# A change to a kernel

A Trainium2 kernel in Tile for eight cores. Each change is traced through the code before it is run; then its result is given, and at the end why.

## The inputs

From the reference program:

~~~python
kernel_name = 'mk_prb_d1_jaxref_r8_b4c78d'
~~~

The reference program's inputs, by name, type and shape, before any split over the cores:

~~~text
L0_attn_x: bfloat16 [1, 1024, 512]
L0_attn_in_proj_w: bfloat16 [18560, 512]
L0_attn_conv_w: bfloat16 [10240, 1, 4]
L0_attn_conv_b: bfloat16 [10240]
L0_attn_dt_bias: bfloat16 [128]
L0_attn_A_log: bfloat16 [128]
L0_attn_D: bfloat16 [128]
L0_attn_norm_w: bfloat16 [8192]
L0_attn_out_proj_w: bfloat16 [512, 8192]
L0_ffn_base_W: bfloat16 [512, 512]
L0_ffn_router_W: bfloat16 [8, 512]
L0_ffn_lora_A: bfloat16 [8, 512, 16]
L0_ffn_lora_B: bfloat16 [8, 16, 512]
~~~

## The kernel

This version passes the check below.

~~~python
from concourse import mybir
import concourse.bass as bass
from concourse.kernels.custom_comms.mesh import tile_mesh_einops_device, tile_mesh_allgather_device
BF = mybir.dt.bfloat16
F32 = mybir.dt.float32
AF = mybir.ActivationFunctionType
OP = mybir.AluOpType
AX = mybir.AxisListType
GRP = [list(range(8))]
EPS = 1e-5
NB, TB = 4, 256
NZ = 8
NBIG = 11
NWARM = 13
def input_shard_spec():
    ax = ("core_a", "core_b", "hbm")
    return {
        "L0_attn_dt_bias": (ax,),
        "L0_attn_A_log": (ax,),
        "L0_attn_D": (ax,),
        "L0_attn_norm_w": (ax,),
        "L0_attn_out_proj_w": (None, ax),
        "L0_ffn_base_W": (ax, None),
        "L0_ffn_lora_B": (None, None, ax),
    }
def kernel(tc, ins, outs):
    nc = tc.nc
    out = outs[0]
    x = ins["L0_attn_x"]
    W = ins["L0_attn_in_proj_w"]
    pid = nc.sync.partition_id()
    pg = nc.gpsimd.partition_id()
    with (
        tc.sbuf_pool(name="cst", bufs=1) as cst,
        tc.sbuf_pool(name="wk", bufs=2) as wk,
        tc.psum_pool(name="pm", bufs=2) as pm,
        tc.psum_pool(name="pd", bufs=2) as pd,
        tc.tile_pool(name="dr", bufs=1, space=bass.MemoryType.DRAM) as dr,
    ):
        def mmps(dtype=F32, n=512):
            return pm.tile([128, n], dtype, tag="mm", name="mm")
        def big():
            return wk.tile([128, 2590], BF, tag="big", name="big", bufs=NBIG)
        x_sb = cst.tile([128, NZ, 512], BF, name="x_sb")
        for q in range(4):
            nc.scalar.dma_start(out=x_sb[:, 2 * q:2 * q + 2, :], in_=x[0, 256 * q:256 * q + 256, :].rearrange("(q p) d -> p q d", p=128))
        WT = cst.tile([128, 4, 2304], BF, name="WT")
        WX = cst.tile([128, 4, 224], BF, name="WX")
        for a, n in ((0, 256), (256, 256), (512, 512)):
            nc.sync.dma_start_transpose(out=WT[:, :, a:a + n], in_=W[bass.ds(pid * 1024 + (8192 + a), n), :])
        nc.sync.dma_start_transpose(out=WT[:, :, 1024:1152], in_=W[bass.ds(pid * 128 + 16384, 128), :])
        nc.sync.dma_start_transpose(out=WT[:, :, 1152:1280], in_=W[bass.ds(pid * 128 + 17408, 128), :])
        nc.sync.dma_start_transpose(out=WX[:, :, 192:208], in_=W[bass.ds(pid * 16 + 18432, 16), :])
        nc.sync.dma_start_transpose(out=WX[:, :, 128:192], in_=ins["L0_ffn_base_W"][:, :])
        NST = 10 + 8
        stage = cst.tile([NST, 128], BF, name="stage")
        cb = ins["L0_attn_conv_b"]
        cw = ins["L0_attn_conv_w"]
        cwst = big()[0:10, 0:512].rearrange("p (c k) -> p c k", k=4)
        rst = big()[0:8, 0:512]
        Dst = cst.tile([8, 2], BF, name="Dst")
        alog = cst.tile([128, 16], BF, name="alog")
        dtb = cst.tile([128, 16], BF, name="dtb")
        lB = cst.tile([128, 64], BF, name="lB")
        xcol = cst.tile([128, NZ, 64], BF, name="xcol")
        def params_a():
            nc.gpsimd.dma_start(out=stage[0:8, :], in_=cb[bass.ds(pg * 1024, 1024)].rearrange("(a c) -> a c", c=128))
            nc.gpsimd.dma_start(out=stage[8:10, :], in_=cb[8192:10240].rearrange("(a g c) -> a g c", a=2, c=128)[:, bass.ds(pg, 1), :].rearrange("a g c -> a (g c)"))
            nc.gpsimd.dma_start(out=cwst[0:8, :, :], in_=cw[bass.ds(pg * 1024, 1024), 0, :].rearrange("(a c) k -> a c k", c=128))
            nc.gpsimd.dma_start(out=cwst[8:10, :, :], in_=cw[8192:10240, 0, :].rearrange("(a g c) k -> a g c k", a=2, c=128)[:, bass.ds(pg, 1), :, :].rearrange("a g c k -> a (g c) k"))
            nc.gpsimd.dma_start(out=rst, in_=ins["L0_ffn_router_W"][:, :])
        def params_l(k):
            nc.gpsimd.dma_start(
                out=WX[:, k, 0:128].rearrange("p (e r) -> p e r", e=8),
                in_=ins["L0_ffn_lora_A"][:, 128 * k:128 * k + 128, :].rearrange("e p r -> p e r"),
            )
        def params_b():
            nc.gpsimd.dma_start(out=dtb[:], in_=ins["L0_attn_dt_bias"][None, :].to_broadcast([128, 16]))
            nc.gpsimd.dma_start(out=alog[:], in_=ins["L0_attn_A_log"][None, :].to_broadcast([128, 16]))
            nc.gpsimd.dma_start(out=stage[10:18, :], in_=ins["L0_attn_norm_w"][:].rearrange("(a c) -> a c", c=128))
            nc.gpsimd.dma_start(out=Dst[:], in_=ins["L0_attn_D"][:].rearrange("(a c) -> a c", c=2))
            nc.gpsimd.dma_start(out=lB[:], in_=ins["L0_ffn_lora_B"][:, :, :].rearrange("e r c -> (e r) c"))
            nc.gpsimd.dma_start(out=xcol[:], in_=x[0, :, bass.ds(pg * 64, 64)].rearrange("(z p) c -> p z c", p=128))
        xnT = cst.tile([128, 4, NZ * 128], BF, name="xnT")
        def ln_stats(q):
            mv = wk.tile([128, 2, 2], F32, name="mv")
            rs = wk.tile([128, 2], F32, name="rs")
            for j in range(2):
                st = wk.tile([128, 6], F32, name="st")
                nc.vector.bn_stats(out=st[:], in_=x_sb[:, 2 * q + j, :])
                nc.vector.bn_aggr(out=mv[:, j, :], in_=st[:])
            nc.vector.tensor_scalar(rs[:], mv[:, :, 1], EPS, None, op0=OP.add)
            nc.gpsimd.tensor_tensor(rs[:], rs[:], mhalf[:], op=OP.pow)
            return mv, rs
        def ln_norm(q, mv, rs):
            for j in range(2):
                t = 2 * q + j
                nc.vector.tensor_scalar(x_sb[:, t, :], x_sb[:, t, :], mv[:, j, 0:1], rs[:, j:j + 1], op0=OP.subtract, op1=OP.mult)
                pt_ = mmps(BF, 512)
                for k in range(4):
                    nc.tensor.transpose(out=pt_[:, 128 * k:128 * k + 128], in_=x_sb[:, t, 128 * k:128 * k + 128], identity=ident[:])
                nc.scalar.activation(xnT[:, :, 128 * t:128 * t + 128], pt_[:].rearrange("p (k t) -> p k t", k=4), AF.Copy)
        us = {}
        hsc = {}
        sg = {}
        xTs = {}
        BT = cst.tile([128, NB, 2, 128], BF, name="BT")
        GRPS = ((0, 4), (4, 4), (8, 2))
        def pair():
            return pd.tile([128, 4, TB], F32, tag="df", name="df")
        def u_start(b):
            u = big()[:].rearrange("p (c t) -> p c t", c=10)
            us[b] = u
            if b == 0:
                nc.vector.memset(u[:, :, 0:3], 0.0)
            else:
                nc.vector.tensor_copy(u[:, :, 0:3], us[b - 1][:, :, TB:TB + 3])
        def u_grp(b, gi):
            t0 = TB * b
            c0, n = GRPS[gi]
            ps = pair()
            for j in range(n):
                ct = c0 + j
                for k in range(4):
                    nc.tensor.matmul(ps[:, j, :], lhsT=WT[:, k, 128 * ct:128 * ct + 128], rhs=xnT[:, k, t0:t0 + TB], start=(k == 0), stop=(k == 3))
            if b < 2:
                nc.scalar.activation(us[b][:, c0:c0 + n, 3:3 + TB], ps[:, 0:n, :], AF.Copy)
            else:
                nc.vector.tensor_copy(us[b][:, c0:c0 + n, 3:3 + TB], ps[:, 0:n, :])
        def ph_u(b):
            if b:
                u_start(b)
            for gi in range(3):
                u_grp(b, gi)
        stks = {}
        def ph_stk(b):
            u = us[b]
            for i in range(4):
                st_ = big()
                sv = st_[:, 0:2560].rearrange("p (c t) -> p c t", c=10)
                stks[b, i] = sv
                for k in range(4):
                    nc.sync.dma_start(out=sv[32 * k:32 * k + 32, :, :], in_=u[32 * i:32 * i + 32, :, k:k + TB])
        def conv_grp(b, gi):
            if gi == 2:
                hsc[b] = wk.tile([128, 10, TB], BF, name="hsc", bufs=4)
            h = hsc[b]
            c0, n = GRPS[gi]
            ps = pair()
            for j in range(n):
                ct = c0 + j
                for i in range(4):
                    nc.tensor.matmul(ps[32 * i:32 * i + 32, j, :], lhsT=CW[:, 4 * ct + i, :], rhs=stks[b, i][:, ct, :], start=True, stop=True, tile_position=(0, 32 * i))
            for j in range(n):
                ct = c0 + j
                nc.scalar.activation(h[:, ct, :], ps[:, j, :], AF.Silu, bias=par[:, ct:ct + 1])
        def ph_xT(b):
            h = hsc[b]
            nc.sync.dma_start_transpose(out=BT[:, b, :, :], in_=h[:, 8, :])
            xT = big()[:, 0:2048].rearrange("p (c t) -> p c t", c=16)
            xTs[b] = xT
            nc.sync.dma_start_transpose(out=xT, in_=h[:, 0:8, :].rearrange("p c t -> p (c t)"))
        CBs = {}
        def ph_cb(b):
            h = hsc[b]
            for zz in range(2):
                cs = slice(128 * zz, 128 * zz + 128)
                pc = mmps()
                nc.tensor.matmul(pc[:, 0:128], lhsT=h[:, 8, cs], rhs=h[:, 9, cs], start=True, stop=True)
                cb_ = wk.tile([128, 128], BF, name="CBm", bufs=8)
                nc.vector.tensor_copy(cb_[:], pc[:, 0:128])
                CBs[2 * b + zz] = cb_
        xdts = {}
        xws = {}
        def ph_xdt(b):
            for zz in range(2):
                z = 2 * b + zz
                xv = xTs[b].rearrange("p (c z) q -> p c z q", z=2)[:, :, zz, :].rearrange("p c (e q) -> p c e q", e=2)
                xdt = wk.tile([128, 16, 64], BF, name="xdt", bufs=8)
                xdts[z] = xdt
                nc.vector.tensor_tensor(xdt[:].rearrange("p (c e) q -> p c e q", e=2), xv, dt[:, z, :].rearrange("p (c e) -> p c e", e=2)[:, :, :, None].to_broadcast([128, 8, 2, 64]), op=OP.mult)
                if z < NZ - 1:
                    xw = wk.tile([128, 16, 64], BF, name="xw", bufs=7)
                    xws[z] = xw
                    nc.gpsimd.tensor_tensor(xw[:], xdt[:], ex3[:, 0, z, :, None].to_broadcast([128, 16, 64]), op=OP.mult)
        def gate_grp(b, gp):
            t0 = TB * b
            if gp == 0:
                sg[b] = wk.tile([128, 8, TB], BF, name="sg", bufs=4)
            ps = pair()
            for j in range(4):
                c0 = 1280 + 128 * (4 * gp + j)
                for k in range(4):
                    nc.tensor.matmul(ps[:, j, :], lhsT=WT[:, k, c0:c0 + 128], rhs=xnT[:, k, t0:t0 + TB], start=(k == 0), stop=(k == 3))
            nc.scalar.activation(sg[b][:, 4 * gp:4 * gp + 4, :], ps[:], AF.Silu)
        exs = cst.tile([128, NZ, 24], F32, name="exs")
        exb = cst.tile([128, NZ, 192], BF, name="exb")
        def extras(t):
            ps = mmps()
            for k in range(4):
                nc.tensor.matmul(ps[:, 0:216], lhsT=xnT[:, k, 128 * t:128 * t + 128], rhs=WX[:, k, 0:216], start=(k == 0), stop=(k == 3))
            nc.vector.tensor_copy(exs[:, t, :], ps[:, 192:216])
            nc.vector.tensor_copy(exb[:, t, :], ps[:, 0:192])
        with tc.manual_schedule():
            wz = big()
            nc.vector.memset(wz[:, 0:512], 0.0)
            u_start(0)
            ident = cst.tile([128, 128], BF, name="ident")
            nc.gpsimd.memset(ident[:], 1.0)
            nc.gpsimd.affine_select(out=ident[:], in_=ident[:], pattern=[[-1, 128]], compare_op=OP.is_equal, fill=0.0, base=0, channel_multiplier=1)
            mhalf = cst.tile([128, 2], F32, name="mhalf")
            nc.gpsimd.memset(mhalf[:], -0.5)
            pz = mmps()
            for _ in range(NWARM):
                nc.tensor.matmul(pz[:], lhsT=wz[:, 0:128], rhs=wz[:, 0:512], start=True, stop=True)
            params_a()
            m0 = ln_stats(0)
            params_l(0)
            m1 = ln_stats(1)
            ln_norm(0, *m0)
            params_l(1)
            params_l(2)
            m2 = ln_stats(2)
            ln_norm(1, *m1)
            params_l(3)
            m3 = ln_stats(3)
            params_b()
            ph_u(0)
            nc.sync.dma_start_transpose(out=WT[:, :, 1280:2304], in_=W[bass.ds(pid * 1024, 1024), :])
            ph_stk(0)
            ln_norm(2, *m2)
            ln_norm(3, *m3)
            tri = cst.tile([128, 128], F32, name="tri")
            nc.gpsimd.memset(tri[:], 1.0)
            nc.gpsimd.affine_select(out=tri[:], in_=tri[:], pattern=[[1, 128]], compare_op=OP.is_ge, fill=0.0, base=0, channel_multiplier=-1)
            trig = cst.tile([128, 128], F32, name="trig")
            nc.gpsimd.memset(trig[:], 1.0)
            nc.gpsimd.affine_select(out=trig[:], in_=trig[:], pattern=[[-1, 128]], compare_op=OP.is_gt, fill=0.0, base=0, channel_multiplier=1)
            ones32 = cst.tile([128, 128], F32, name="ones32")
            nc.gpsimd.memset(ones32[:], 1.0)
            ones1 = cst.tile([128, 1], BF, name="ones1")
            nc.gpsimd.memset(ones1[:], 1.0)
            pref = cst.tile([128, 8], F32, name="pref")
            for e in range(8):
                nc.gpsimd.memset(pref[:, e:e + 1], float(8 - e))
            dmod = cst.tile([128, 32], BF, name="dmod")
            nc.gpsimd.memset(dmod[:], 1.0)
            for g in range(4):
                s = slice(32 * g, 32 * g + 32)
                nc.gpsimd.affine_select(out=dmod[s, :], in_=dmod[s, :], pattern=[[-1, 32]], compare_op=OP.is_equal, fill=0.0, base=0, channel_multiplier=1)
            sel = big()[:, 0:512].rearrange("p (i k r) -> p i k r", i=4, k=4)
            nc.gpsimd.tensor_copy(sel, ident[:].rearrange("p (i r) -> p i r", i=4)[:, :, None, :].to_broadcast([128, 4, 4, 32]))
            ph_u(1)
            pr = mmps(BF, 512)
            for k in range(4):
                nc.tensor.transpose(out=pr[:, 8 * k:8 * k + 8], in_=rst[:, 128 * k:128 * k + 128], identity=ident[:8, :8])
            nc.vector.tensor_copy(WX[:, :, 208:216], pr[:, 0:32].rearrange("p (k e) -> p k e", k=4))
            pp = mmps(BF, 1024)
            nc.tensor.transpose(out=pp[:, 0:NST], in_=stage[:], identity=ident[:NST, :NST])
            Dex = cst.tile([8, 2, 64], BF, name="Dex")
            nc.vector.tensor_copy(Dex[:], Dst[:, :, None].to_broadcast([8, 2, 64]))
            nc.tensor.transpose(out=pp[:, 18:26], in_=Dex[:].rearrange("p a b -> p (a b)"), identity=ident[:8, :8])
            for k in range(4):
                nc.tensor.transpose(out=pp[:, 32 + 10 * k:42 + 10 * k], in_=cwst[:, :, k], identity=ident[:10, :10])
            par = cst.tile([128, 26], F32, name="par")
            nc.vector.tensor_copy(par[:], pp[:, 0:26])
            cwc = cst.tile([128, 4, 10], BF, name="cwc")
            nc.vector.tensor_copy(cwc[:], pp[:, 32:72].rearrange("p (k c) -> p k c", k=4))
            pw = mmps()
            for i in range(4):
                nc.tensor.matmul(pw[:, 40 * i:40 * i + 40], lhsT=sel[:, i, :, :], rhs=cwc[:], start=True, stop=True)
            W4 = cst.tile([128, 10, 4], BF, name="W4")
            for k in range(4):
                s = slice(32 * k, 32 * k + 32)
                nc.vector.tensor_copy(W4[s, :, :].rearrange("p c i -> p i c"), pw[s, 0:160].rearrange("p (i k c) -> p i k c", i=4, k=4)[:, :, k, :])
            CW = cst.tile([128, 40, 32], BF, name="CW")
            nc.vector.tensor_tensor(CW[:], W4[:].rearrange("p c i -> p (c i)")[:, :, None].to_broadcast([128, 40, 32]), dmod[:, None, :].to_broadcast([128, 40, 32]), op=OP.mult)
            dgD = cst.tile([128, 8, 128], BF, name="dgD")
            for ct in range(8):
                nc.vector.tensor_scalar(dgD[:, ct, :], ident[:], par[:, 18 + ct:19 + ct], None, op0=OP.mult)
            for t in range(NZ):
                extras(t)
            def sm(name, dt_=F32, shape=(128, NZ, 16)):
                return cst.tile(list(shape), dt_, name=name)
            lg = exs[:, :, 16:24]
            shp = [128, NZ, 8]
            def rt(name, s=shp):
                return cst.tile(list(s), F32, name=name)
            m1 = rt("m1", (128, NZ)); m2 = rt("m2", (128, NZ)); km = rt("km", (128, NZ))
            key = rt("key"); s1 = rt("s1"); s2 = rt("s2"); l2 = rt("l2")
            e21 = rt("e21", (128, NZ)); w1 = rt("w1", (128, NZ)); w2 = rt("w2", (128, NZ))
            bc = lambda t_: t_[:, :, None].to_broadcast(shp)
            prb = pref[:, None, :].to_broadcast(shp)
            v = sm("v")
            nc.vector.tensor_tensor(v[:], exs[:, :, 0:16], dtb[:, None, :].to_broadcast([128, NZ, 16]), op=OP.add)
            na = sm("na")
            nc.vector.scalar_tensor_tensor(na[:], v[:], -1.0, v[:], op0=OP.mult, op1=OP.min)
            nc.vector.tensor_reduce(out=m1[:], in_=lg, axis=AX.X, op=OP.max)
            nc.vector.tensor_tensor(key[:], lg, bc(m1), op=OP.is_equal)
            nc.vector.tensor_tensor(key[:], key[:], prb, op=OP.mult)
            nc.vector.tensor_reduce(out=km[:], in_=key[:], axis=AX.X, op=OP.max)
            nc.vector.tensor_tensor(s1[:], key[:], bc(km), op=OP.is_equal)
            nc.vector.scalar_tensor_tensor(l2[:], s1[:], -3.0e38, lg, op0=OP.mult, op1=OP.add)
            nc.vector.tensor_reduce(out=m2[:], in_=l2[:], axis=AX.X, op=OP.max)
            nc.vector.tensor_tensor(e21[:], m2[:], m1[:], op=OP.subtract)
            Aex = cst.tile([128, 16], F32, name="Aex")
            nc.scalar.activation(Aex[:], alog[:], AF.Exp)
            nc.scalar.activation(na[:], na[:], AF.Exp)
            nc.scalar.activation(e21[:], e21[:], AF.Exp)
            nc.scalar.activation(na[:], na[:], AF.Ln, bias=1.0)
            dt = sm("dt")
            nc.vector.scalar_tensor_tensor(dt[:], v[:], 0.0, na[:], op0=OP.max, op1=OP.add)
            nc.vector.tensor_scalar(dt[:], dt[:], 100.0, None, op0=OP.min)
            Adt = sm("Adt")
            nc.vector.scalar_tensor_tensor(Adt[:], dt[:], -1.0, Aex[:, None, :].to_broadcast([128, NZ, 16]), op0=OP.mult, op1=OP.mult)
            Adf = Adt[:].rearrange("p z h -> p (z h)")
            La = cst.tile([128, 2, NZ, 128], BF, name="La")
            nc.gpsimd.memset(La[0:64], 0.0)
            nc.gpsimd.memset(La[64:128], 1.0)
            for lh in range(2):
                nc.gpsimd.affine_select(out=La[0:64, lh, 0, :], in_=La[0:64, lh, 0, :], pattern=[[-1, 128]], compare_op=OP.is_ge, fill=-3.0e38, base=64 * lh, channel_multiplier=1)
            nc.gpsimd.tensor_copy(La[0:64, :, 1:NZ, :], La[0:64, :, 0:1, :].to_broadcast([64, 2, NZ - 1, 128]))
            oh = cst.tile([128, 128], BF, name="oh")
            nc.gpsimd.tensor_copy(oh[0:64, 0:64], ident[0:64, 0:64])
            nc.gpsimd.tensor_copy(oh[0:64, 64:128], ident[0:64, 0:64])
            nc.gpsimd.memset(oh[64:128, :], -1.0)
            nc.gpsimd.affine_select(out=oh[64:128, 0:16], in_=oh[64:128, 0:16], pattern=[[-3, 16]], compare_op=OP.is_ge, fill=0.0, base=-3, channel_multiplier=1)
            nc.gpsimd.affine_select(out=oh[64:128, 0:16], in_=oh[64:128, 0:16], pattern=[[3, 16]], compare_op=OP.is_ge, fill=0.0, base=5, channel_multiplier=-1)
            Ras = []
            for i in range(2):
                Ra = cst.tile([128, 16, 128], BF, name=f"Ra{i}")
                nc.gpsimd.tensor_copy(Ra[0:64], oh[0:64, None, :].to_broadcast([64, 16, 128]))
                nc.gpsimd.tensor_copy(Ra[64:128], oh[64:128, 0:16, None].to_broadcast([64, 16, 128]))
                Ras.append(Ra)
            ph_u(2)
            ph_stk(1)
            pa = mmps()
            nc.tensor.matmul(pa[:, 0:128], lhsT=Adf, rhs=tri[:], start=True, stop=True)
            nc.tensor.matmul(pa[:, 128:256], lhsT=trig[:], rhs=Adf, start=True, stop=True)
            nc.tensor.matmul(pa[:, 256:384], lhsT=ones32[:], rhs=Adf, start=True, stop=True)
            a32 = cst.tile([128, 128], F32, name="a32")
            acc = cst.tile([128, 256], F32, name="acc")
            nc.vector.tensor_copy(a32[:], pa[:, 0:128])
            nc.vector.tensor_copy(acc[:], pa[:, 128:384])
            P3 = cst.tile([128, 3, 128], BF, name="P3")
            r1 = cst.tile([128, 128], F32, name="r1")
            hi_of = lambda t_: t_[:].bitcast(BF).rearrange("p (l two) -> p l two", two=2)[:, :, 1]
            nc.vector.tensor_copy(P3[:, 0, :], hi_of(a32))
            nc.vector.tensor_tensor(r1[:], a32[:], P3[:, 0, :], op=OP.subtract)
            nc.vector.tensor_copy(P3[:, 1, :], hi_of(r1))
            nc.vector.tensor_tensor(P3[:, 2, :], r1[:], P3[:, 1, :], op=OP.subtract)
            dp = dr.tile([128, 3, 128], BF, name="dp")
            dpe = dr.tile([128, 128], BF, name="dpe")
            nc.sync.dma_start(out=dp[:], in_=P3[:])
            dpv = dp[:].rearrange("(z h) q l -> (h q) z l", z=NZ)
            dpw = dp[:].rearrange("(z h) q l -> z q h l", z=NZ)
            nc.vector.tensor_tensor(key[:], l2[:], bc(m2), op=OP.is_equal)
            nc.vector.tensor_tensor(key[:], key[:], prb, op=OP.mult)
            nc.vector.tensor_reduce(out=km[:], in_=key[:], axis=AX.X, op=OP.max)
            nc.vector.tensor_tensor(s2[:], key[:], bc(km), op=OP.is_equal)
            nc.vector.tensor_scalar(w1[:], e21[:], 1.0, None, op0=OP.add)
            nc.vector.reciprocal(w1[:], w1[:])
            nc.vector.tensor_tensor(w2[:], e21[:], w1[:], op=OP.mult)
            nc.vector.tensor_tensor(s1[:], s1[:], bc(w1), op=OP.mult)
            nc.vector.tensor_tensor(s2[:], s2[:], bc(w2), op=OP.mult)
            nc.vector.tensor_tensor(s1[:], s1[:], s2[:], op=OP.add)
            nc.vector.tensor_scalar(s1[:], s1[:], 2.0, None, op0=OP.mult)
            midw = big()[:, 0:1024].rearrange("p (z t) -> p z t", z=NZ)
            for z in range(NZ):
                nc.gpsimd.tensor_tensor(midw[:, z, :].rearrange("p (e r) -> p e r", e=8), exb[:, z, 0:128].rearrange("p (e r) -> p e r", e=8), s1[:, z, :, None].to_broadcast([128, 8, 16]), op=OP.mult)
            gate_grp(0, 0)
            conv_grp(0, 2)
            gate_grp(0, 1)
            conv_grp(0, 0)
            gate_grp(1, 0)
            conv_grp(0, 1)
            ph_stk(2)
            ph_u(3)
            ph_cb(0)
            gate_grp(1, 1)
            conv_grp(1, 2)
            gate_grp(2, 0)
            conv_grp(1, 0)
            gate_grp(2, 1)
            conv_grp(1, 1)
            ph_cb(1)
            ex3 = cst.tile([128, 2, NZ, 16], F32, name="ex3")
            nc.scalar.activation(ex3[:].rearrange("p a z h -> p (a z h)"), acc[:], AF.Exp)
            eA = cst.tile([128, 128], BF, name="eA")
            nc.scalar.activation(eA[:], a32[:], AF.Exp)
            nc.sync.dma_start(out=dpe[:], in_=eA[:])
            ph_xT(0)
            ph_xT(1)
            pt_ = mmps(BF, 1024)
            for z in range(NZ):
                nc.tensor.transpose(out=pt_[:, 128 * z:128 * z + 128], in_=midw[:, z, :], identity=ident[:])
            midT = big()
            nc.vector.tensor_copy(midT[:, 0:1024], pt_[:])
            for lh in range(2):
                nc.sync.dma_start(out=La[67:115, lh, :, :], in_=dpv)
            def ra_load(z):
                nc.sync.dma_start(out=Ras[z % 2][64:67, :, :], in_=dpw[z])
            for z in range(2):
                ra_load(z)
            WoS = x_sb
            nc.sync.dma_start_transpose(out=WoS[:], in_=ins["L0_attn_out_proj_w"][:, :])
            ph_xdt(0)
            gate_grp(3, 0)
            conv_grp(2, 2)
            gate_grp(3, 1)
            conv_grp(2, 0)
            pi = mmps()
            for z in range(NZ):
                nc.tensor.matmul(pi[:, 64 * z:64 * z + 64], lhsT=midT[:, 128 * z:128 * z + 128], rhs=lB[:], start=True, stop=True)
            ffx = cst.tile([128, NZ, 64], F32, name="ffx")
            nc.vector.tensor_tensor(ffx[:], pi[:].rearrange("p (z c) -> p z c", z=NZ), exb[:, :, 128:192], op=OP.add)
            nc.gpsimd.tensor_tensor(ffx[:], ffx[:], xcol[:], op=OP.add)
            conv_grp(2, 1)
            ph_stk(3)
            ph_cb(2)
            ph_xdt(1)
            for ct in range(8):
                nc.vector.tensor_scalar(WoS[:, ct, :], WoS[:, ct, :], par[:, 10 + ct:11 + ct], None, op0=OP.mult)
            ph_xT(2)
            WTf = WT[:].rearrange("p k c -> p (k c)")
            Es = {}
            Ms = {}
            Css = {}
            pts = {}
            rgs = {}
            ys = {}
            g2s = {}
            st8 = {"S": None, "Sd": None}
            def eab(z):
                return WTf[:, 2048 * (z % 2):2048 * (z % 2) + 2048]
            def eab_load(z):
                nc.sync.dma_start(out=eab(z), in_=dpe[16 * z:16 * z + 16, :].rearrange("h l -> (h l)")[None, :].to_broadcast([128, 2048]))
            def exps(z):
                E = big()
                Ev = E[:, 0:2048].rearrange("p (h l) -> p h l", h=16)
                Es[z] = Ev
                Ra = Ras[z % 2]
                for hg in range(2):
                    df = pair()
                    dv = df[:].rearrange("p (a b) t -> p a (b t)", a=2)
                    for lh in range(2):
                        nc.tensor.matmul(dv[:, lh, :], lhsT=La[0:115, lh, z, :], rhs=Ra[0:115, 8 * hg:8 * hg + 8, 64 * lh:64 * lh + 64], start=True, stop=True)
                    nc.scalar.activation(Ev[:, 8 * hg:8 * hg + 8, :].rearrange("p h (a l) -> p a h l", a=2), dv.rearrange("p a (h l) -> p a h l", h=8), AF.Exp)
                if z + 2 < NZ:
                    ra_load(z + 2)
            def mk(z, part):
                b, zz = divmod(z, 2)
                if part == 0:
                    M = big()
                    Mv = M[:, 0:2048].rearrange("p (h l) -> p h l", h=16)
                    Ms[z] = Mv
                    nc.vector.tensor_tensor(Mv, Es[z], CBs[z][:, None, :].to_broadcast([128, 16, 128]), op=OP.mult)
                elif z > 0:
                    Cs = WTf[:, 4096 + 2048 * (z % 2):6144 + 2048 * (z % 2)].rearrange("p (h l) -> p h l", h=16)
                    Css[z] = Cs
                    nc.vector.tensor_tensor(Cs, eab(z).rearrange("p (h l) -> p h l", h=16), hsc[b][:, 9, 128 * zz:128 * zz + 128][:, None, :].to_broadcast([128, 16, 128]), op=OP.mult)
            def ymm(z):
                b, zz = divmod(z, 2)
                cs = slice(128 * zz, 128 * zz + 128)
                h = hsc[b]
                pys = [pm.tile([128, 4, 128], F32, tag="y", name="py") for _ in range(2)]
                for ct in range(8):
                    py = pys[ct // 4]
                    nc.tensor.matmul(py[:, ct % 4, :], lhsT=dgD[:, ct, :], rhs=h[:, ct, cs], start=(ct % 4 == 0), stop=False, skip_group_check=True)
                for ct in range(8):
                    py = pys[ct // 4]
                    for e in range(2):
                        hd = 2 * ct + e
                        nc.tensor.matmul(py[64 * e:64 * e + 64, ct % 4, :], lhsT=xdts[z][:, hd, :], rhs=Ms[z][:, hd, :], start=False, stop=(z == 0 and ct % 4 == 3), tile_position=(0, 64 * e), skip_group_check=True)
                if z > 0:
                    S = st8["S"]
                    for ct in range(8):
                        py = pys[ct // 4]
                        for e in range(2):
                            hd = 2 * ct + e
                            nc.tensor.matmul(py[64 * e:64 * e + 64, ct % 4, :], lhsT=S[:, hd, :], rhs=Css[z][:, hd, :], start=False, stop=(ct % 4 == 3), tile_position=(0, 64 * e), skip_group_check=True)
                y = xnT[:, z % 2, :].rearrange("p (c t) -> p c t", c=8)
                ys[z] = y
                for hf in range(2):
                    nc.vector.tensor_tensor(y[:, 4 * hf:4 * hf + 4, :], pys[hf][:], sg[b][:, 4 * hf:4 * hf + 4, cs], op=OP.mult)
                g2 = xnT[:, 2 + z % 2, :].rearrange("p (c t) -> p c t", c=8)
                g2s[z] = g2
                nc.scalar.activation(g2, y, AF.Square)
            def states(z):
                b, zz = divmod(z, 2)
                Sn = wk.tile([128, 16, 64], BF, name="S")
                for hf in range(2):
                    pst = mmps()
                    nc.tensor.matmul(pst[:], lhsT=BT[:, b, zz, :], rhs=xws[z][:, 8 * hf:8 * hf + 8, :], start=True, stop=True)
                    o = Sn[:, 8 * hf:8 * hf + 8, :]
                    pv = pst[:].rearrange("p (h q) -> p h q", h=8)
                    if z == 0:
                        nc.vector.tensor_copy(o, pv)
                    else:
                        nc.vector.tensor_tensor(o, pv, st8["Sd"][:, 8 * hf:8 * hf + 8, :], op=OP.add)
                st8["S"] = Sn
                if z + 1 < NZ - 1:
                    Sd = WTf[:, 8192:9216].rearrange("p (h q) -> p h q", h=16)
                    nc.gpsimd.tensor_tensor(Sd, Sn[:], ex3[:, 1, z + 1, :, None].to_broadcast([128, 16, 64]), op=OP.mult)
                    st8["Sd"] = Sd
            def stat(z):
                b, zz = divmod(z, 2)
                pq = mmps()
                for ct in range(8):
                    nc.tensor.matmul(pq[:, 0:1], lhsT=g2s[z][:, ct, :], rhs=ones1[:], start=(ct == 0), stop=(ct == 7))
                rg = wk.tile([128, 1], F32, name="rg")
                nc.vector.tensor_scalar(rg[:], pq[:, 0:1], 1.0 / 1024, EPS, op0=OP.mult, op1=OP.add)
                nc.gpsimd.tensor_tensor(rg[:], rg[:], mhalf[:, 0:1], op=OP.pow)
                rgs[z] = rg
            def outp(z):
                b, zz = divmod(z, 2)
                rg = rgs[z]
                po = mmps()
                for ct in range(8):
                    nc.tensor.matmul(po[:], lhsT=ys[z][:, ct, :], rhs=WoS[:, ct, :], start=(ct == 0), stop=(ct == 7))
                if zz == 0:
                    pts[b] = wk.tile([128, 8, 2, 64], BF, name="pt")
                nc.scalar.activation(pts[b][:, :, zz, :], po[:].rearrange("p (s f) -> p s f", s=8), AF.Copy, scale=rg[:, 0:1])
            rsds = {}
            def reduce(b):
                rsd = wk.tile([128, 128], BF, name="rsd")
                rsds[b] = rsd
                tile_mesh_einops_device(tc, rsd[:], pts[b][:].rearrange("p s z f -> p (s z f)"), reduce="R p (S f) -> S p f", op=OP.add, replica_groups=GRP)
            def gather(b):
                fin = wk.tile([128, 2, 64], BF, name="fin")
                nc.vector.tensor_tensor(fin[:], rsds[b][:].rearrange("p (z f) -> p z f", z=2), ffx[:, 2 * b:2 * b + 2, :], op=OP.add)
                og = wk.tile([128, 2, 512], BF, name="og", bufs=1)
                tile_mesh_allgather_device(tc, og[:], fin[:], "R p z f -> S p z (R f)", replica_groups=GRP)
                nc.sync.dma_start(out=out[0, TB * b:TB * b + TB, :].rearrange("(z p) d -> p z d", p=128), in_=og[:])
            exps(0)
            eab_load(1)
            mk(0, 0)
            exps(1)
            eab_load(2)
            for z in range(NZ):
                if z + 2 < NZ:
                    exps(z + 2)
                if z < NZ - 1:
                    states(z)
                if z + 1 < NZ:
                    mk(z + 1, 0)
                if z > 0:
                    stat(z - 1)
                if z + 1 < NZ:
                    mk(z + 1, 1)
                if z >= 4 and z % 2 == 0:
                    gather(z // 2 - 2)
                if z >= 3 and z % 2 == 1:
                    reduce(z // 2 - 1)
                ymm(z)
                if z + 3 < NZ:
                    eab_load(z + 3)
                if z > 0:
                    outp(z - 1)
                if z == 0:
                    ph_xdt(2)
                if z == 1:
                    conv_grp(3, 2)
                    conv_grp(3, 0)
                    conv_grp(3, 1)
                    ph_cb(3)
                    ph_xT(3)
                    ph_xdt(3)
            stat(NZ - 1)
            gather(2)
            outp(NZ - 1)
            reduce(3)
            gather(3)
~~~

## The check

Each version is built for the chip and then run in the instruction-level simulator with its race detector on. The run must end, and the outputs must be finite and agree with the reference within bounds. A version can fail by a data race, a semaphore race, a deadlock, NaN or inf, wrong values, a read of memory that it has not written, or a refusal by the build. The simulator fills memory that was never written with NaN and refuses most reads of bytes that still belong to an earlier tile. Tile gives a tile its slot at its first write; tiles of one tag take their slots in the order in which the code first writes them, while other ready work may be reordered; a deadlock over slots is found when the kernel is built.

## Change 1, to the kernel above

~~~diff
--- before.py
+++ after.py
@@ -11,7 +11,7 @@
 NB, TB = 4, 256
 NZ = 8
 NBIG = 11
-NWARM = 13
+NWARM = 16
 def input_shard_spec():
     ax = ("core_a", "core_b", "hbm")
     return {
@@ -142,11 +142,11 @@
                 for k in range(4):
                     nc.sync.dma_start(out=sv[32 * k:32 * k + 32, :, :], in_=u[32 * i:32 * i + 32, :, k:k + TB])
         def conv_grp(b, gi):
-            if gi == 2:
+            if gi == 4:
                 hsc[b] = wk.tile([128, 10, TB], BF, name="hsc", bufs=4)
             h = hsc[b]
-            c0, n = GRPS[gi]
-            ps = pair()
+            c0, n = 2 * gi, 2
+            ps = mmps()[:].rearrange("p (c t) -> p c t", c=2)
             for j in range(n):
                 ct = c0 + j
                 for i in range(4):
@@ -210,9 +210,11 @@
             nc.gpsimd.affine_select(out=ident[:], in_=ident[:], pattern=[[-1, 128]], compare_op=OP.is_equal, fill=0.0, base=0, channel_multiplier=1)
             mhalf = cst.tile([128, 2], F32, name="mhalf")
             nc.gpsimd.memset(mhalf[:], -0.5)
-            pz = mmps()
-            for _ in range(NWARM):
-                nc.tensor.matmul(pz[:], lhsT=wz[:, 0:128], rhs=wz[:, 0:512], start=True, stop=True)
+            pz = pm.tile([128, 512], F32, tag="y", name="pz")
+            def warm(n):
+                for _ in range(n):
+                    nc.tensor.matmul(pz[:], lhsT=wz[:, 0:128], rhs=wz[:, 0:512], start=True, stop=True)
+            warm(NWARM)
             params_a()
             m0 = ln_stats(0)
             params_l(0)
@@ -221,13 +223,14 @@
             params_l(1)
             params_l(2)
             m2 = ln_stats(2)
+            warm(2)
             ln_norm(1, *m1)
             params_l(3)
             m3 = ln_stats(3)
             params_b()
             ph_u(0)
+            ph_stk(0)
             nc.sync.dma_start_transpose(out=WT[:, :, 1280:2304], in_=W[bass.ds(pid * 1024, 1024), :])
-            ph_stk(0)
             ln_norm(2, *m2)
             ln_norm(3, *m3)
             tri = cst.tile([128, 128], F32, name="tri")
@@ -250,36 +253,14 @@
                 nc.gpsimd.affine_select(out=dmod[s, :], in_=dmod[s, :], pattern=[[-1, 32]], compare_op=OP.is_equal, fill=0.0, base=0, channel_multiplier=1)
             sel = big()[:, 0:512].rearrange("p (i k r) -> p i k r", i=4, k=4)
             nc.gpsimd.tensor_copy(sel, ident[:].rearrange("p (i r) -> p i r", i=4)[:, :, None, :].to_broadcast([128, 4, 4, 32]))
-            ph_u(1)
             pr = mmps(BF, 512)
             for k in range(4):
                 nc.tensor.transpose(out=pr[:, 8 * k:8 * k + 8], in_=rst[:, 128 * k:128 * k + 128], identity=ident[:8, :8])
             nc.vector.tensor_copy(WX[:, :, 208:216], pr[:, 0:32].rearrange("p (k e) -> p k e", k=4))
-            pp = mmps(BF, 1024)
-            nc.tensor.transpose(out=pp[:, 0:NST], in_=stage[:], identity=ident[:NST, :NST])
-            Dex = cst.tile([8, 2, 64], BF, name="Dex")
-            nc.vector.tensor_copy(Dex[:], Dst[:, :, None].to_broadcast([8, 2, 64]))
-            nc.tensor.transpose(out=pp[:, 18:26], in_=Dex[:].rearrange("p a b -> p (a b)"), identity=ident[:8, :8])
-            for k in range(4):
-                nc.tensor.transpose(out=pp[:, 32 + 10 * k:42 + 10 * k], in_=cwst[:, :, k], identity=ident[:10, :10])
-            par = cst.tile([128, 26], F32, name="par")
-            nc.vector.tensor_copy(par[:], pp[:, 0:26])
-            cwc = cst.tile([128, 4, 10], BF, name="cwc")
-            nc.vector.tensor_copy(cwc[:], pp[:, 32:72].rearrange("p (k c) -> p k c", k=4))
-            pw = mmps()
-            for i in range(4):
-                nc.tensor.matmul(pw[:, 40 * i:40 * i + 40], lhsT=sel[:, i, :, :], rhs=cwc[:], start=True, stop=True)
-            W4 = cst.tile([128, 10, 4], BF, name="W4")
-            for k in range(4):
-                s = slice(32 * k, 32 * k + 32)
-                nc.vector.tensor_copy(W4[s, :, :].rearrange("p c i -> p i c"), pw[s, 0:160].rearrange("p (i k c) -> p i k c", i=4, k=4)[:, :, k, :])
-            CW = cst.tile([128, 40, 32], BF, name="CW")
-            nc.vector.tensor_tensor(CW[:], W4[:].rearrange("p c i -> p (c i)")[:, :, None].to_broadcast([128, 40, 32]), dmod[:, None, :].to_broadcast([128, 40, 32]), op=OP.mult)
-            dgD = cst.tile([128, 8, 128], BF, name="dgD")
-            for ct in range(8):
-                nc.vector.tensor_scalar(dgD[:, ct, :], ident[:], par[:, 18 + ct:19 + ct], None, op0=OP.mult)
             for t in range(NZ):
                 extras(t)
+            u_start(1)
+            u_grp(1, 0)
             def sm(name, dt_=F32, shape=(128, NZ, 16)):
                 return cst.tile(list(shape), dt_, name=name)
             lg = exs[:, :, 16:24]
@@ -308,6 +289,27 @@
             nc.scalar.activation(na[:], na[:], AF.Exp)
             nc.scalar.activation(e21[:], e21[:], AF.Exp)
             nc.scalar.activation(na[:], na[:], AF.Ln, bias=1.0)
+            pp = mmps(BF, 1024)
+            nc.tensor.transpose(out=pp[:, 0:NST], in_=stage[:], identity=ident[:NST, :NST])
+            Dex = cst.tile([8, 2, 64], BF, name="Dex")
+            nc.vector.tensor_copy(Dex[:], Dst[:, :, None].to_broadcast([8, 2, 64]))
+            nc.tensor.transpose(out=pp[:, 18:26], in_=Dex[:].rearrange("p a b -> p (a b)"), identity=ident[:8, :8])
+            for k in range(4):
+                nc.tensor.transpose(out=pp[:, 32 + 10 * k:42 + 10 * k], in_=cwst[:, :, k], identity=ident[:10, :10])
+            par = cst.tile([128, 26], F32, name="par")
+            nc.vector.tensor_copy(par[:], pp[:, 0:26])
+            cwc = cst.tile([128, 4, 10], BF, name="cwc")
+            nc.vector.tensor_copy(cwc[:], pp[:, 32:72].rearrange("p (k c) -> p k c", k=4))
+            pw = mmps()
+            for i in range(4):
+                nc.tensor.matmul(pw[:, 40 * i:40 * i + 40], lhsT=sel[:, i, :, :], rhs=cwc[:], start=True, stop=True)
+            W4 = cst.tile([128, 10, 4], BF, name="W4")
+            for k in range(4):
+                s = slice(32 * k, 32 * k + 32)
+                nc.vector.tensor_copy(W4[s, :, :].rearrange("p c i -> p i c"), pw[s, 0:160].rearrange("p (i k c) -> p i k c", i=4, k=4)[:, :, k, :])
+            u_grp(1, 1)
+            u_grp(1, 2)
+            ph_stk(1)
             dt = sm("dt")
             nc.vector.scalar_tensor_tensor(dt[:], v[:], 0.0, na[:], op0=OP.max, op1=OP.add)
             nc.vector.tensor_scalar(dt[:], dt[:], 100.0, None, op0=OP.min)
@@ -332,16 +334,18 @@
                 nc.gpsimd.tensor_copy(Ra[0:64], oh[0:64, None, :].to_broadcast([64, 16, 128]))
                 nc.gpsimd.tensor_copy(Ra[64:128], oh[64:128, 0:16, None].to_broadcast([64, 16, 128]))
                 Ras.append(Ra)
-            ph_u(2)
-            ph_stk(1)
+            u_start(2)
+            u_grp(2, 0)
             pa = mmps()
             nc.tensor.matmul(pa[:, 0:128], lhsT=Adf, rhs=tri[:], start=True, stop=True)
             nc.tensor.matmul(pa[:, 128:256], lhsT=trig[:], rhs=Adf, start=True, stop=True)
             nc.tensor.matmul(pa[:, 256:384], lhsT=ones32[:], rhs=Adf, start=True, stop=True)
             a32 = cst.tile([128, 128], F32, name="a32")
-            acc = cst.tile([128, 256], F32, name="acc")
             nc.vector.tensor_copy(a32[:], pa[:, 0:128])
-            nc.vector.tensor_copy(acc[:], pa[:, 128:384])
+            ex3 = cst.tile([128, 2, NZ, 16], F32, name="ex3")
+            nc.scalar.activation(ex3[:].rearrange("p a z h -> p (a z h)"), pa[:, 128:384], AF.Exp)
+            eA = cst.tile([128, 128], BF, name="eA")
+            nc.scalar.activation(eA[:], pa[:, 0:128], AF.Exp)
             P3 = cst.tile([128, 3, 128], BF, name="P3")
             r1 = cst.tile([128, 128], F32, name="r1")
             hi_of = lambda t_: t_[:].bitcast(BF).rearrange("p (l two) -> p l two", two=2)[:, :, 1]
@@ -352,8 +356,16 @@
             dp = dr.tile([128, 3, 128], BF, name="dp")
             dpe = dr.tile([128, 128], BF, name="dpe")
             nc.sync.dma_start(out=dp[:], in_=P3[:])
+            nc.sync.dma_start(out=dpe[:], in_=eA[:])
             dpv = dp[:].rearrange("(z h) q l -> (h q) z l", z=NZ)
             dpw = dp[:].rearrange("(z h) q l -> z q h l", z=NZ)
+            CW = cst.tile([128, 40, 32], BF, name="CW")
+            nc.vector.tensor_tensor(CW[:], W4[:].rearrange("p c i -> p (c i)")[:, :, None].to_broadcast([128, 40, 32]), dmod[:, None, :].to_broadcast([128, 40, 32]), op=OP.mult)
+            dgD = cst.tile([128, 8, 128], BF, name="dgD")
+            for ct in range(8):
+                nc.vector.tensor_scalar(dgD[:, ct, :], ident[:], par[:, 18 + ct:19 + ct], None, op0=OP.mult)
+            u_grp(2, 1)
+            u_grp(2, 2)
             nc.vector.tensor_tensor(key[:], l2[:], bc(m2), op=OP.is_equal)
             nc.vector.tensor_tensor(key[:], key[:], prb, op=OP.mult)
             nc.vector.tensor_reduce(out=km[:], in_=key[:], axis=AX.X, op=OP.max)
@@ -369,59 +381,61 @@
             for z in range(NZ):
                 nc.gpsimd.tensor_tensor(midw[:, z, :].rearrange("p (e r) -> p e r", e=8), exb[:, z, 0:128].rearrange("p (e r) -> p e r", e=8), s1[:, z, :, None].to_broadcast([128, 8, 16]), op=OP.mult)
             gate_grp(0, 0)
+            conv_grp(0, 4)
+            conv_grp(0, 0)
+            gate_grp(0, 1)
+            conv_grp(0, 1)
             conv_grp(0, 2)
-            gate_grp(0, 1)
-            conv_grp(0, 0)
             gate_grp(1, 0)
-            conv_grp(0, 1)
-            ph_stk(2)
-            ph_u(3)
-            ph_cb(0)
-            gate_grp(1, 1)
-            conv_grp(1, 2)
-            gate_grp(2, 0)
-            conv_grp(1, 0)
-            gate_grp(2, 1)
-            conv_grp(1, 1)
-            ph_cb(1)
-            ex3 = cst.tile([128, 2, NZ, 16], F32, name="ex3")
-            nc.scalar.activation(ex3[:].rearrange("p a z h -> p (a z h)"), acc[:], AF.Exp)
-            eA = cst.tile([128, 128], BF, name="eA")
-            nc.scalar.activation(eA[:], a32[:], AF.Exp)
-            nc.sync.dma_start(out=dpe[:], in_=eA[:])
-            ph_xT(0)
-            ph_xT(1)
+            conv_grp(0, 3)
             pt_ = mmps(BF, 1024)
             for z in range(NZ):
                 nc.tensor.transpose(out=pt_[:, 128 * z:128 * z + 128], in_=midw[:, z, :], identity=ident[:])
             midT = big()
             nc.vector.tensor_copy(midT[:, 0:1024], pt_[:])
+            ph_stk(2)
+            u_start(3)
+            ph_xT(0)
             for lh in range(2):
                 nc.sync.dma_start(out=La[67:115, lh, :, :], in_=dpv)
             def ra_load(z):
                 nc.sync.dma_start(out=Ras[z % 2][64:67, :, :], in_=dpw[z])
             for z in range(2):
                 ra_load(z)
+            gate_grp(1, 1)
+            for gi in range(3):
+                u_grp(3, gi)
+            ph_cb(0)
+            conv_grp(1, 4)
+            conv_grp(1, 0)
+            gate_grp(2, 0)
+            conv_grp(1, 1)
+            conv_grp(1, 2)
+            gate_grp(2, 1)
+            conv_grp(1, 3)
+            ph_cb(1)
+            ph_xT(1)
+            ph_stk(3)
             WoS = x_sb
             nc.sync.dma_start_transpose(out=WoS[:], in_=ins["L0_attn_out_proj_w"][:, :])
             ph_xdt(0)
             gate_grp(3, 0)
+            conv_grp(2, 4)
+            conv_grp(2, 0)
+            gate_grp(3, 1)
+            conv_grp(2, 1)
             conv_grp(2, 2)
-            gate_grp(3, 1)
-            conv_grp(2, 0)
             pi = mmps()
             for z in range(NZ):
                 nc.tensor.matmul(pi[:, 64 * z:64 * z + 64], lhsT=midT[:, 128 * z:128 * z + 128], rhs=lB[:], start=True, stop=True)
             ffx = cst.tile([128, NZ, 64], F32, name="ffx")
             nc.vector.tensor_tensor(ffx[:], pi[:].rearrange("p (z c) -> p z c", z=NZ), exb[:, :, 128:192], op=OP.add)
             nc.gpsimd.tensor_tensor(ffx[:], ffx[:], xcol[:], op=OP.add)
-            conv_grp(2, 1)
-            ph_stk(3)
+            conv_grp(2, 3)
             ph_cb(2)
             ph_xdt(1)
             for ct in range(8):
                 nc.vector.tensor_scalar(WoS[:, ct, :], WoS[:, ct, :], par[:, 10 + ct:11 + ct], None, op0=OP.mult)
-            ph_xT(2)
             WTf = WT[:].rearrange("p k c -> p (k c)")
             Es = {}
             Ms = {}
@@ -558,11 +572,14 @@
                 if z > 0:
                     outp(z - 1)
                 if z == 0:
+                    ph_xT(2)
                     ph_xdt(2)
                 if z == 1:
-                    conv_grp(3, 2)
+                    conv_grp(3, 4)
                     conv_grp(3, 0)
                     conv_grp(3, 1)
+                    conv_grp(3, 2)
+                    conv_grp(3, 3)
                     ph_cb(3)
                     ph_xT(3)
                     ph_xdt(3)
~~~

### Trace

1. Hunks in order.
- `NWARM` 13 to 16.
- `conv_grp`: five groups of two columns, `ps` from `mmps()` (tag "mm", one bank) instead of `pair()` (tag "df").
- `pz` moves to tag "y"; `warm(n)` is added, with `warm(2)` before `ln_norm(1)`.
- `ph_stk(0)` goes before the WT[1280:2304] transpose.
- `ph_u(1)` and `ph_u(2)` are split into `u_start`/`u_grp`; the pp/cwc/pw/W4 block moves after the Ln; `ph_stk(1)` moves ahead of `u_start(2)`.
- `acc` goes; `ex3` and `eA` read `pa` directly; the `dpe` store, CW and dgD move.
- The mid section is reordered: midT, `ph_stk(2)`, `u_start(3)`, `ph_xT(0)`, La/Ra loads, `u_grp(3,*)`, conv 1, `ph_xT(1)`, `ph_stk(3)`.
- `ph_xT(2)` moves to loop trip z=0; conv 3 gets five calls.

2. conv indices. `c0, n = 2 * gi, 2` with gi 4,0,1,2,3 gives columns 8-9, 0-1, 2-3, 4-5, 6-7, all ten. The calls for b=0, 1, 2 and 3 each list all five, with 4 first, so `hsc[b]` exists when `h = hsc[b]` runs. `ph_cb(b)` reads columns 8 and 9 and follows `conv_grp(b,4)`. Closed.

3. conv PSUM. `mmps()` is 512 fp32 = 2048 bytes, one bank; the rearrangement gives [128,2,256]. Could `start=True` at j=1 destroy j=0? The Trainium skill's PSUM page says the first matmul of a group clears bits over the bank and quadrants, not data. Each output is a single start/stop matmul, so nothing later accumulates on j=0. The four i are column tiles on disjoint quadrants, with K=128, so no two different row tiles meet. Both activations come after all eight matmuls and are ordered by the tile dependency. Closed.

4. PSUM space. pm: mm 2 banks and y 2 banks; pd: df is 4·256·4 = 4096 bytes, 2 banks, times 2 = 4. Total 8, as before; `pz` is 2048 bytes and fits tag y's bank. Its last access is `warm(2)`; `py` of `ymm(0)` comes much later. `wz` is read by `warm(2)`, so it stays live to that point; it was filled by `nc.vector.memset(wz[:, 0:512], 0.0)`. Closed.

5. Names and producers for moved blocks.
- `stage`, `cwst`, `Dst`: loaded by `params_a`/`params_b`, before pp.
- `rst` to `pr` to WX[208:216]: still before `extras`, which reads WX 0:216.
- `sel`: written before pw.
- W4, then CW after `dmod`; `par` before dgD; both come before `conv_grp(0,4)`.
- `ex3` is made at `pa`, before `ph_xdt(0)`. `acc` has no reader left.
- `dpe` is allocated before its store, which now follows eA; `eab_load(1)` reads it much later.
- `ra_load` is defined before `exps`.
- `u_grp(1,0)` needs xnT tokens 256-511, from `ln_norm(1)`; `u_grp(2,*)` needs 512-767, from `ln_norm(2)`. Both precede it.
Closed.

6. `pa` readers. The vector copy `a32` and two scalar activations read one bank. Is there a bank conflict? The skill's PSUM page warns that read against read collides too. The accesses are on one pool tile, whose same-bank pairs of two engines are serialized. Shapes: 256 columns into 2·8·16 = 256, and 128 into 128; fp32 PSUM reads by ScalarE are legal, outputs lie in SBUF. The values equal the old copies, which were fp32 to fp32. Closed.

7. mm order. PE issues extras, `u_grp(1,0)`, pp, pw, `u_grp(1,1)`. pw waits for cwc on vector, which waits for pp and earlier router work; that router work needs `exs`, from extras. `u_grp(1,1)` evacuates on scalar, after the Exp/Ln run whose inputs are vector results (`na`, `e21`) and the loaded `alog`, already earlier in order. No edge runs backwards, and each mm tile's readers stand before the third next mm tile's first write. In trip z=1 the five conv tiles are evacuated by scalar immediately. Closed.

8. Tag "big", 11 slots, counted at first writes.
- wz, u0, cwst, rst: 4. stk0 x4: 8. sel: 9 at most. u1: 10 at most.
- Before `ph_stk(1)`: wz, u0, cwst, rst and sel have had their last accesses; live are stk0 (4) and u1. stk1 makes 9.
- u2: 10; u1 ends at `u_start(2)`: 9. midw: 10.
- conv 0 ends stk0: 6. midT: 7; midw ends: 6.
- stk2: 10. u3: 11; u2 ends at `u_start(3)`: 10. xT0: 11.
- conv 1 ends stk1: 7. xT1: 8. stk3 needs four: 12.
The twelve are stk2 (4), stk3 (4), u3, midT, xT0, xT1. One exceeds 11. The earlier ordering had `ph_stk(3)` after conv 2 and `pi`, so this is new.

9. Is the fourth stk3 tile a cycle? Its first write is a sync DMA. It needs any one release. xT0 ends with the two vector ops `nc.vector.tensor_tensor(xdt[:]...` of `ph_xdt(0)`, printed later. Those ops read xT0 (sync transpose, already issued ahead of stk3) and `dt`, and write xdt, whose tag has 8 slots. Vector work before them (`ph_cb(1)`, u3 evacuation) depends on PE, and PE at that point depends on stk1 and xnT, not on stk3. Nothing in the chain needs the blocked DMA or the sync transfer behind it, the WoS transpose.
The next big first write after stk3 is E of `exps(0)`, so the same-tag order blocks nobody needed. Other ready work may pass, so vector reaches `ph_xdt(0)`, xT0 frees, stk3[3] proceeds. It is a stall, not a cycle, provided the build does not demand a slot in strict whole-program order under `tc.manual_schedule()`; that rule's code is left out.

10. Loop occupancy. Before `exps(0)`: stk3 only, 4, since midT ended at `pi`, u3 at `ph_stk(3)` and xT1 at `ph_xdt(1)`. M0, E1, E2: 7; M1: 8; after mk and ymm: 6; xT2: 7, freed by `ph_xdt(2)`. Trip z=1 adds E3 and M2, then conv 3 frees stk3. Later trips hold only E and M tiles and xT3, far below 11.

11. `ph_xT(2)` at z=0. hsc[2] is complete from conv 2. BT[:,2] is first read by `states(4)`, xT2 by `ph_xdt(2)` on the next line. On the sync queue it follows `eab_load(3)`, which overwrites slot 1 after `mk(1,1)` has read it in the same trip. Closed. The transposes stay on the one sync stream, and `reduce(0)` at z=3 still comes after `ph_xT(3)`.

12. WT reuse. The last weight reads are `u_grp(3)` and `gate_grp(3,1)`, all before `eab_load(1)` overwrites WTf[2048:4096]. xnT is first reused as `y` in `ymm(0)`, after the last gate. La rows 67-114 are loaded after the gpsimd memset and before `exps(0)`. Closed.

13. Weighing. No wrong index, unwritten read or illegal operand was found. The riskiest access is the first write of the fourth stk3 tile, twelfth in an 11-slot tag; it is closed by `ph_xdt(0)`'s vector reads of xT0, which do not depend on it. The forecast is a pass, with a slot deadlock at build as the remaining risk.

Verdict before the run: it passes the check (chance of passing: 77 in 100).

### Result

The version passed the check.

## Why change 1 passed

A near version deadlocked:

~~~text
concourse.bass_interp.DeadlockException: Deadlock detected!
Tile df_874 (needed by I-875, InstMatmult from kernel.py::125) is waiting for a slot of tag 'df' (without tag= or offset=, a tile's tag is its name) of pool 'pd' (bufs=2); all of that tag's slots are held by df_838, df_856.
Tile big_836 (needed by I-837, InstTensorCopy from kernel.py::117) is waiting for a slot of tag 'big' (without tag= or offset=, a tile's tag is its name) of pool 'wk' (bufs=11); all of that tag's slots are held by big_533, big_538, big_543, big_548, big_580, big_670, big_791, big_796, big_801, big_806, big_812.
[cut]
~~~

From that version to this one:

~~~diff
--- before.py
+++ after.py
@@ -389,5 +389,11 @@
             gate_grp(1, 0)
             conv_grp(0, 3)
+            pt_ = mmps(BF, 1024)
+            for z in range(NZ):
+                nc.tensor.transpose(out=pt_[:, 128 * z:128 * z + 128], in_=midw[:, z, :], identity=ident[:])
+            midT = big()
+            nc.vector.tensor_copy(midT[:, 0:1024], pt_[:])
             ph_stk(2)
+            u_start(3)
             ph_xT(0)
             for lh in range(2):
@@ -398,11 +404,7 @@
                 ra_load(z)
             gate_grp(1, 1)
-            ph_u(3)
+            for gi in range(3):
+                u_grp(3, gi)
             ph_cb(0)
-            pt_ = mmps(BF, 1024)
-            for z in range(NZ):
-                nc.tensor.transpose(out=pt_[:, 128 * z:128 * z + 128], in_=midw[:, z, :], identity=ident[:])
-            midT = big()
-            nc.vector.tensor_copy(midT[:, 0:1024], pt_[:])
             conv_grp(1, 4)
             conv_grp(1, 0)
~~~

The place that separates the two versions is the 11-slot tag "big" around `u_start(3)`. The rule, from the check's text and the message: a tile takes a slot at its first write and must wait if all are held.

In the near version `ph_xT(0)` came before `ph_u(3)`. The eleven holders match stk1 (four), u2, midw, stk2 (four) and xT0, with `big_836` as u3. u2 is last read by the very copy that waits. stk1 ends at the conv 1 calls, stk2 at the conv 2 calls and midw at the transposes, all later on PE. xT0 ends at `ph_xdt(0)`, later on vector. PE had likely filled `df_838` and `df_856` with u3 groups and needed `df_874`. Their evacuations are vector copies into u3, behind the blocked copy. Neither engine can move.

Here `u_start(3)` stands before `ph_xT(0)`. The count is stk1, u2, midT and stk2 = 10, u3 = 11; u2 then ends, leaving 10, and xT0 makes 11. The moved transposes also end midw early, so midT replaces it. By the same count that move alone would leave u3 twelfth, so the early `u_start(3)` is likely the deciding line (not run).

On a chip. No chip run of this version is shown, and a pass in the simulator leaves that open.

The trace in hindsight. The forecast was right. Step 8 decided it: its counts, recounted, hold, including u3 at 11 and xT0 at 11. It did not say that u3 after `ph_xT(0)` would be a twelfth tile with no way out; step 13 named stk3's fourth tile as riskiest instead.

Step 7 states too weak a limit, though not an untrue one, in "before the third next mm tile's first write": with `bufs=2` the limit is the second next, which the code meets.

Step 9's "Other ready work may pass" holds between engines: in the near run PE took `df_838` and `df_856` past the blocked vector copy. Within vector's own order the near run speaks against it: `ph_xdt(0)`, likely ready, did not pass the blocked copy. Its conclusion stands, since vector has no blocked instruction ahead of `ph_xdt(0)`. Step 9 rested on left-out scheduling code; the pass settles that the build finds no slot cycle here.

To carry over. When tiles of one tag are reordered under a manual schedule, count live slots at each first write. Where a tile would be one too many, check that some holder's last reader is not the waiting instruction itself, nor behind it on its own engine, nor behind work that waits, directly or through other work, for that instruction or for one queued behind it.
